# A change to a kernel

A Trainium2 kernel in raw Bass. Each change is traced through the code before it is run; then its result is given, and at the end why.

## The inputs

From the reference program:

~~~python
kernel_name = 'mk_gnn_resnorm_d2_gnn_r16_f9fbe6'
~~~

The reference program's inputs, by name, type and shape:

~~~text
x: float32 [6250, 256]
src: int32 [100000]
dst: int32 [100000]
edge_attr_194: float32 [100000, 194]
edge_weight: float32 [100000]
L0_gnn_W1: float32 [256, 256]
L0_gnn_b1: float32 [256]
L0_gnn_W2: float32 [256, 256]
L0_gnn_b2: float32 [256]
L1_gnn_Wq1: float32 [256, 256]
L1_gnn_bq1: float32 [256]
L1_gnn_Wk1: float32 [256, 256]
L1_gnn_bk1: float32 [256]
L1_gnn_Wv1: float32 [256, 256]
L1_gnn_bv1: float32 [256]
L1_gnn_We1: float32 [194, 256]
L1_gnn_Ws1: float32 [256, 256]
L1_gnn_bs1: float32 [256]
L1_gnn_Wq2: float32 [256, 256]
L1_gnn_bq2: float32 [256]
L1_gnn_Wk2: float32 [256, 256]
L1_gnn_bk2: float32 [256]
L1_gnn_Wv2: float32 [256, 256]
L1_gnn_bv2: float32 [256]
L1_gnn_We2: float32 [194, 256]
L1_gnn_Ws2: float32 [256, 256]
L1_gnn_bs2: float32 [256]
~~~

## The kernel

This version passes the check below.

~~~python
from contextlib import ExitStack
import numpy as np
import concourse.bass as bass
from concourse import mybir
P = 128
OWN = P - 1
D = 256
H = 4
C = D // H
KD = D // P
BATCH = 31
ROWS = 32
VALS = D + H
BIG = float(2.0 ** 100)
LEAKY = 0.2
NORM_EPS = 1e-12
LN_EPS = 1e-5
SUM_EPS = 1e-16
F32 = mybir.dt.float32
BF16 = mybir.dt.bfloat16
I32 = mybir.dt.int32
ALU = mybir.AluOpType
ACT = mybir.ActivationFunctionType
class Shapes:
    def __init__(self, nodes, edges, attrs):
        self.nodes, self.edges, self.attrs = nodes, edges, attrs
        self.tiles = -(-edges // OWN)
        self.blocks = -(-nodes // P)
        self.rows = self.blocks * P
        self.cols = self.tiles * OWN + 1
        self.ka = -(-attrs // 32) * 16
        self.front, self.behind = self.rows - 2, self.rows - 1
        assert nodes <= self.rows - 2
class Lane:
    def __init__(self, sem):
        self.sem, self.count, self.program, self.seen = sem, 0, [], {}
    def _add(self, build, after, sem, step):
        waits = []
        for mark in after:
            if mark is not None and self.seen.get(id(mark[0]), 0) < mark[1]:
                self.seen[id(mark[0])] = mark[1]
                waits.append(mark)
        self.program.append((waits, build, sem, step))
    def do(self, build, after=()):
        self._add(build, after, self.sem, 1)
        self.count += 1
        return self.sem, self.count
    def dma(self, build, slot, after=()):
        self._add(build, after, slot.sem, 16)
        slot.count += 16
        return slot.sem, slot.count
    def hold(self, after):
        self._add(None, after, None, 0)
    def play(self, eng):
        for waits, build, sem, step in self.program:
            for s, value in waits:
                eng.wait_ge(s, value)
            if build is not None:
                build(eng).then_inc(sem, step)
class Slot:
    def __init__(self, sem):
        self.sem, self.count = sem, 0
class Phase:
    def __init__(self, nc, name):
        self.nc, self.name, self.stack = nc, name, ExitStack()
    def __enter__(self):
        self.stack.__enter__()
        self.pe, self.dve, self.act, self.pool, self.sp = (
            Lane(self.sem(n)) for n in ("pe", "dve", "act", "pool", "sp"))
        return self
    def sb(self, name, shape, dtype=F32):
        return self.stack.enter_context(self.nc.sbuf_tensor(f"{self.name}_{name}", shape, dtype))
    def psum(self, name):
        return self.stack.enter_context(self.nc.psum_tensor(f"{self.name}_{name}", [P, 512], F32))
    def sem(self, name):
        return self.stack.enter_context(self.nc.semaphore(f"{self.name}_{name}_done"))
    def slots(self, name, n):
        return [Slot(self.sem(f"{name}{i}")) for i in range(n)]
    def __exit__(self, kind, *rest):
        if kind is None:
            with self.nc.Block() as block:
                for start, lane in ((block.tensor, self.pe), (block.vector, self.dve), (block.scalar, self.act),
                                    (block.gpsimd, self.pool), (block.sync, self.sp)):
                    start(lane.play)
        return self.stack.__exit__(kind, *rest)
def rows_of(table, index):
    return dict(in_=table, in_offset=bass.IndirectOffsetOnAxis(ap=index, axis=0))
def constants(nc, keep, t, s):
    k = {}
    def sb(name, shape, dtype=F32):
        k[name] = keep.enter_context(nc.sbuf_tensor(name, shape, dtype))
        return k[name]
    ident = sb("ident", [P, P])
    slot_of = sb("slot_of", [P, P])
    upto = sb("upto", [P, P])
    run_end = sb("run_end", [P, s.tiles])
    src = sb("src_sb", [P, s.tiles], I32)
    dst = sb("dst_sb", [P, s.tiles], I32)
    weight = sb("weight_sb", [P, s.tiles])
    last_row = sb("last_row", [P, s.blocks], I32)
    has_edge = sb("has_edge", [P, s.blocks])
    groups = -(-s.tiles // P)
    with Phase(nc, "setup") as ph:
        pe, dve, pool, sp = ph.pe, ph.dve, ph.pool, ph.sp
        load = ph.slots("load", 5)
        got_src = sp.dma(lambda e: e.dma_start(src[:], t["src_cols"]), load[0])
        got_dst = sp.dma(lambda e: e.dma_start(dst[:], t["dst_cols"]), load[0])
        got_w = sp.dma(lambda e: e.dma_start(weight[:], t["weight_cols"]), load[0])
        z = pool.do(lambda e: e.memset(ident[:], 0.0))
        m_id = pool.do(lambda e: e.affine_select(
            out=ident[:], in_=ident[:], compare_op=ALU.not_equal, fill=1.0, base=0,
            pattern=[[-1, P]], channel_multiplier=1), [z])
        iota = ph.sb("iota", [P, P])
        m_io = pool.do(lambda e: e.iota(iota[:], pattern=[[1, P]], base=0, channel_multiplier=0,
                                        allow_small_or_imprecise_dtypes=True))
        a = pool.do(lambda e: e.iota(slot_of[:], pattern=[[1, P]], base=0, channel_multiplier=0,
                                     allow_small_or_imprecise_dtypes=True))
        a = pool.do(lambda e: e.memset(slot_of[:, 0:1], float(P - 1)), [a])
        b = pool.do(lambda e: e.memset(upto[:], 1.0))
        b = pool.do(lambda e: e.affine_select(
            out=upto[:], in_=upto[:], compare_op=ALU.is_ge, fill=0.0, base=0,
            pattern=[[1, P]], channel_multiplier=-1), [b])
        b = pool.do(lambda e: e.memset(upto[:, 0:1], 1.0), [b])
        d_int = [ph.sb(f"d_int{i}", [P, P], I32) for i in range(2)]
        d_f = [ph.sb(f"d_f{i}", [P, P]) for i in range(2)]
        same = [ph.sb(f"same{i}", [P, P]) for i in range(2)]
        ends = [ph.sb(f"ends{i}", [P, P]) for i in range(2)]
        turned = ph.psum("turned")
        zero = [dve.do(lambda e, x=x: e.memset(x[:], 0.0)) for x in same + ends]
        same_m = zero[:2]
        copied = [None, None]
        pe_read = [zero[2], zero[3]]
        for g in range(groups):
            n, u = min(P, s.tiles - g * P), g % 2
            m = sp.dma(lambda e, g=g, n=n, u=u: e.dma_start(d_int[u][0:n, :], t["dst_rows"][g * P:g * P + n, :]),
                       load[1 + u], [copied[u]])
            m = copied[u] = dve.do(lambda e, n=n, u=u: e.tensor_copy(d_f[u][0:n, :], d_int[u][0:n, :]), [m, same_m[u]])
            m = same_m[u] = dve.do(lambda e, n=n, u=u: e.tensor_tensor(
                same[u][0:n, 0:P - 1], d_f[u][0:n, 1:P], d_f[u][0:n, 0:P - 1], ALU.is_equal), [m, same_m[u]])
            m = dve.do(lambda e, n=n, u=u: e.tensor_tensor_scan(
                ends[u][0:n, ::-1], same[u][0:n, ::-1], iota[0:n, ::-1], 0.0, ALU.mult, ALU.max),
                [m, m_io, pe_read[u]])
            m = pe_read[u] = pe.do(lambda e, n=n, u=u: e.transpose(
                turned[:, u * P:u * P + n], ends[u][0:n, :], ident[0:n, 0:n]), [m, m_id])
            dve.do(lambda e, g=g, n=n, u=u: e.tensor_copy(
                run_end[:, g * P:g * P + n], turned[:, u * P:u * P + n]), [m])
            pe_read[u] = (dve.sem, dve.count)
        sp.hold([got_src, got_dst, got_w])
    return k
def single_rows(nc, keep, t, s):
    batches = -(-s.tiles // BATCH)
    singles = keep.enter_context(nc.sbuf_tensor("singles", [1, batches, H * ROWS + 1], F32))
    with Phase(nc, "single") as ph:
        dve, sp = ph.dve, ph.sp
        ends = ph.sb("ends", [1, 2, s.tiles], I32)
        endf = ph.sb("endf", [1, 2, s.tiles])
        pen = ph.sb("pen", [1, s.tiles])
        load = ph.slots("load", 1)[0]
        sp.dma(lambda e: e.dma_start(ends[:, 0, :], t["dst_cols"][0:1, :]), load)
        m = sp.dma(lambda e: e.dma_start(ends[:, 1, :], t["dst_cols"][P - 1:P, :]), load)
        z = dve.do(lambda e: e.memset(singles[:], -BIG))
        m = dve.do(lambda e: e.tensor_copy(endf[:], ends[:]), [m])
        m = dve.do(lambda e: e.tensor_tensor(pen[:], endf[:, 0, :], endf[:, 1, :], ALU.not_equal), [m])
        m = dve.do(lambda e: e.tensor_scalar(pen[:], pen[:], -BIG, None, ALU.mult), [m])
        for j in range(batches):
            n = min(BATCH, s.tiles - j * BATCH)
            for h in range(H):
                dve.do(lambda e, j=j, n=n, h=h: e.tensor_copy(
                    singles[:, j, ROWS * h + 1:ROWS * h + 1 + n], pen[:, j * BATCH:j * BATCH + n]), [m, z])
    return singles
class RunSums:
    GROUP = 4
    def __init__(self, ph, k, s, width, table):
        self.ph, self.k, self.s, self.width, self.table = ph, k, s, width, table
        self.mask = ph.sb("run_mask", [P, 3, P])
        self.vals = ph.sb("vals", [P, 3, width])
        self.out = [ph.psum("sum0"), ph.psum("sum1")]
        self.rows = ph.sb("sum_rows", [P, 2, self.GROUP, width])
        self.stores = ph.slots("store", 2)
        self.product, self.evac, self.stored = {}, {}, {}
        self.view = table.rearrange("(t p) c -> p t c", p=P)
    def make_mask(self, i):
        k, u = self.k, i % 3
        return self.ph.dve.do(lambda e: e.scalar_tensor_tensor(
            self.mask[:, u, :], k["slot_of"][:], k["run_end"][:, i:i + 1], k["upto"][:], ALU.is_le, ALU.mult),
            [self.product.get(i - 3)])
    def carry(self, i, after, scale=None):
        act, dve, v = self.ph.act, self.ph.dve, self.vals
        w, u = self.width, i % 3
        if i == 0:
            return dve.do(lambda e: e.memset(v[0:1, u, :], 0.0), after)
        prev = self.out[(i - 1) % 2]
        if scale is None:
            return act.do(lambda e: e.activation(v[0:1, u, :], prev[0:1, 0:w], ACT.Copy),
                          after + [self.product[i - 1]])
        m = dve.do(lambda e: e.tensor_tensor(
            v[0:1, u, 0:D].rearrange("p (h c) -> p h c", h=H), prev[0:1, 0:D].rearrange("p (h c) -> p h c", h=H),
            scale.unsqueeze(2).to_broadcast([1, H, C]), ALU.mult), after + [self.product[i - 1]])
        return dve.do(lambda e: e.tensor_tensor(v[0:1, u, D:w], prev[0:1, D:w], scale, ALU.mult), [m])
    def sum(self, i, after):
        ph, w, u, grp = self.ph, self.width, i % 3, self.GROUP
        out = self.out[i % 2]
        self.product[i] = ph.pe.do(lambda e: e.matmul(
            out[:, 0:w], self.mask[:, u, :], self.vals[:, u, :], start=True, stop=True),
            after + [self.evac.get(i - 2)])
        g, q = i // grp, i % grp
        self.evac[i] = ph.act.do(lambda e: e.activation(
            self.rows[:, g % 2, q, :], out[:, 0:w], ACT.Copy), [self.product[i], self.stored.get(g - 2)])
        if q == grp - 1 or i == self.s.tiles - 1:
            self.stored[g] = ph.sp.dma(lambda e: e.dma_start(
                self.view[:, g * grp:g * grp + q + 1, :], self.rows[:, g % 2, 0:q + 1, :]),
                self.stores[g % 2], [self.evac[i]])
    def finish(self):
        self.ph.sp.hold([(x.sem, x.count) for x in self.stores])
def edge_pass_weighted(nc, k, t, s, table):
    with Phase(nc, "e0") as ph:
        pe, dve, act, pool, sp = ph.pe, ph.dve, ph.act, ph.pool, ph.sp
        NX = 6
        x = ph.sb("x", [P, NX, D])
        got = ph.slots("x", NX)
        sums = RunSums(ph, k, s, D, table)
        ident = k["ident"]
        load = ph.slots("load", 1)[0]
        num = ph.sb("num", [P, s.tiles], I32)
        part = ph.sb("part", [P, s.tiles], I32)
        hi = ph.sb("hi", [P, s.tiles])
        lo = ph.sb("lo", [P, s.tiles])
        iota = ph.sb("iota", [P, P], BF16)
        one_hi = ph.sb("one_hi", [P, 2, s.blocks], BF16)
        one_lo = ph.sb("one_lo", [P, 2, P], BF16)
        count = ph.psum("count")
        m = sp.dma(lambda e: e.dma_start(num[:], t["dst_next_cols"]), load)
        m1 = dve.do(lambda e: e.tensor_scalar(part[:], num[:], P.bit_length() - 1, None, ALU.arith_shift_right), [m])
        m_hi = dve.do(lambda e: e.tensor_copy(hi[:], part[:]), [m1])
        m2 = dve.do(lambda e: e.tensor_scalar(part[:], num[:], P - 1, None, ALU.bitwise_and), [m_hi])
        m_lo = dve.do(lambda e: e.tensor_copy(lo[:], part[:]), [m2])
        m_io = pool.do(lambda e: e.iota(iota[:], pattern=[[1, P]], base=0, channel_multiplier=0,
                                        allow_small_or_imprecise_dtypes=True))
        counted = {}
        weighted, carried = {}, {}
        mask = {}
        for i in range(s.tiles + 2):
            if i < s.tiles:
                u = i % NX
                m_x = pool.dma(lambda e, i=i, u=u: e.indirect_dma_start(
                    out=x[:, u, :], out_offset=None, **rows_of(t["x_rows"], k["src_sb"][:, i:i + 1])),
                    got[u], [weighted.get(i - NX)])
                mask[i] = sums.make_mask(i)
                m = dve.do(lambda e, i=i: e.tensor_scalar(one_lo[:, i % 2, :], iota[:], lo[:, i:i + 1], None, ALU.is_equal),
                           [m_lo, m_io, counted.get(i - 2)])
                m = dve.do(lambda e, i=i: e.tensor_scalar(one_hi[:, i % 2, :], iota[:, 0:s.blocks], hi[:, i:i + 1], None,
                                                          ALU.is_equal), [m_hi, counted.get(i - 2)])
                counted[i] = pe.do(lambda e, i=i: e.matmul(
                    count[0:s.blocks, 0:P], one_hi[:, i % 2, :], one_lo[:, i % 2, :],
                    start=(i == 0), stop=(i == s.tiles - 1)), [m])
                weighted[i] = act.do(lambda e, i=i, u=u: e.activation(
                    sums.vals[:, i % 3, :], x[:, u, :], ACT.Copy, scale=k["weight_sb"][:, i:i + 1]),
                    [m_x, sums.product.get(i - 3)])
                c = sums.carry(i, [weighted[i]])
                sums.sum(i, [mask[i], c])
        sums.finish()
        B = s.blocks
        cnt = ph.sb("cnt", [B, P])
        run = ph.sb("run", [B, P])
        before = ph.sb("before", [B, B])
        has = ph.sb("has", [B, P])
        base = ph.sb("base", [B, 1])
        small = ph.psum("small")
        m_b = pool.do(lambda e: e.memset(before[:], 1.0))
        m_b = pool.do(lambda e: e.affine_select(
            out=before[:], in_=before[:], compare_op=ALU.is_ge, fill=0.0, base=-1,
            pattern=[[1, B]], channel_multiplier=-1), [m_b])
        m = dve.do(lambda e: e.tensor_copy(cnt[:], count[0:B, 0:P]), [counted[s.tiles - 1]])
        m_has = dve.do(lambda e: e.tensor_scalar(has[:], cnt[:], 0.0, None, ALU.is_gt), [m])
        m = dve.do(lambda e: e.tensor_tensor_scan(run[:], cnt[:], cnt[:], 0.0, ALU.add, ALU.bypass), [m])
        m2 = pe.do(lambda e: e.matmul(small[0:B, 0:1], before[:], run[:, P - 1:P], start=True, stop=True), [m, m_b])
        m2 = dve.do(lambda e: e.tensor_copy(base[:], small[0:B, 0:1]), [m2])
        m = dve.do(lambda e: e.tensor_scalar(run[:], run[:], base[:, 0:1], -1.0, ALU.add, ALU.add), [m, m2])
        m = dve.do(lambda e: e.tensor_scalar(run[:], run[:], 0.0, None, ALU.max), [m])
        m = pe.do(lambda e: e.transpose(small[:, 128:128 + B], run[:], ident[0:B, 0:B]), [m, m2])
        m_has = pe.do(lambda e: e.transpose(small[:, 256:256 + B], has[:], ident[0:B, 0:B]), [m_has])
        dve.do(lambda e: e.tensor_copy(k["last_row"][:], small[:, 128:128 + B]), [m_has])
        dve.do(lambda e: e.tensor_copy(k["has_edge"][:], small[:, 256:256 + B]), [m_has])
def edge_pass_attention(nc, name, k, t, s, w_edge, kv_rows, q_rows, singles, table):
    CH = 8
    STEPS = 14
    LAG = BATCH + STEPS
    NV, NKV, NQ, NE = LAG + 4, 6, 6, 3
    ident = k["ident"]
    batches = -(-s.tiles // BATCH)
    T = s.tiles
    with Phase(nc, name) as ph:
        pe, dve, act, pool, sp = ph.pe, ph.dve, ph.act, ph.pool, ph.sp
        sums = RunSums(ph, k, s, VALS, table)
        we = ph.sb("we", [s.ka, 2, D])
        ea = ph.sb("ea", [s.ka, NE, 2, CH * OWN + 1])
        kv = ph.sb("kv", [P, NKV, 2, D])
        q = ph.sb("q", [P, NQ, D])
        kj = ph.sb("kj", [P, 2, D])
        vj = ph.sb("vj", [P, NV, D])
        logit = ph.sb("logit", [P, 2, H, ROWS])
        ex = ph.sb("ex", [P, 2, H, ROWS])
        pe_e = [ph.psum("e0"), ph.psum("e1")]
        flat, back, small = ph.psum("flat"), ph.psum("back"), ph.psum("small")
        d_int = ph.sb("d_int", [P, 2, P], I32)
        d_f = ph.sb("d_f", [P, P])
        pen = ph.sb("pen", [P, 2, P + 1])
        lr = ph.sb("lr", [P, 2, P])
        fw = ph.sb("fw", [P, P])
        mx = ph.sb("mx", [P, P])
        ends = ph.sb("ends", [P, 2])
        RW = H * ROWS
        row_f = ph.sb("row_f", [1, RW + 2])
        row_b = ph.sb("row_b", [1, RW + 2])
        out_f = ph.sb("out_f", [1, RW + 2])
        out_b = ph.sb("out_b", [1, RW + 2])
        old = ph.sb("old", [1, H])
        scale = ph.sb("scale", [1, 2, H])
        got_kv, got_q, got_ea, got_d = (ph.slots(n, c) for n, c in (("kv", NKV), ("q", NQ), ("ea", NE), ("d", 2)))
        w_slot = ph.slots("w", 1)[0]
        got_w = sp.dma(lambda e: e.dma_start(we[:], w_edge), w_slot)
        z0 = dve.do(lambda e: e.memset(logit[:], 0.0))
        z1 = dve.do(lambda e: e.memset(pen[:], 0.0))
        z2 = dve.do(lambda e: e.memset(row_f[:], -BIG))
        z3 = dve.do(lambda e: e.memset(out_f[:], -BIG))
        z4 = dve.do(lambda e: e.memset(out_b[:], -BIG))
        z5 = dve.do(lambda e: e.memset(old[:], -BIG))
        ea_mark, ea_read, e_done = {}, {}, {}
        kj_read, v_written, v_read, dots = {}, {}, {}, {}
        turned, ex_ready, scaled = {}, {}, {}
        st = {}
        pen_read, lr_read, ex_read = {}, {}, {}
        def load_attrs(c):
            n = min(CH, T - c * CH) * OWN + 1
            ea_mark[c] = sp.dma(lambda e: e.dma_start(
                ea[:, c % NE, :, 0:n], t["attr_cols"][:, :, c * CH * OWN:c * CH * OWN + n]),
                got_ea[c % NE], [ea_read.get(c - NE)])
        def gather(i):
            u, w = i % NKV, i % NQ
            st["kv", i] = pool.dma(lambda e: e.indirect_dma_start(
                out=kv[:, u, :, :].rearrange("p a d -> p (a d)"), out_offset=None,
                **rows_of(kv_rows, k["src_sb"][:, i:i + 1])), got_kv[u], [v_written.get(i - NKV), kj_read.get(i - NKV)])
            st["q", i] = pool.dma(lambda e: e.indirect_dma_start(
                out=q[:, w, :], out_offset=None, **rows_of(q_rows, k["dst_sb"][:, i:i + 1])),
                got_q[w], [dots.get(i - NQ)])
        def logits(i):
            c, off = i // CH, (i % CH) * OWN
            for a in range(2):
                m = pe.do(lambda e, a=a: e.matmul(
                    pe_e[i % 2][:, 0:D], ea[:, c % NE, a, off:off + P], we[:, a, :], start=(a == 0), stop=(a == 1)),
                    [ea_mark[c], got_w, v_written.get(i - 2), kj_read.get(i - 2)])
            ea_read[c] = m
            j, r = i // BATCH, i % BATCH + 1
            mk = kj_read[i] = dve.do(lambda e: e.tensor_tensor(
                kj[:, i % 2, :], kv[:, i % NKV, 0, :], pe_e[i % 2][:, 0:D], ALU.add), [st["kv", i], m, dots.get(i - 2)])
            v_written[i] = dve.do(lambda e: e.tensor_tensor(
                vj[:, i % NV, :], kv[:, i % NKV, 1, :], pe_e[i % 2][:, 0:D], ALU.add), [v_read.get(i - NV)])
            for h in range(H):
                hs = slice(h * C, h * C + C)
                m = dve.do(lambda e, h=h, hs=hs: e.tensor_tensor_reduce(
                    kj[:, i % 2, hs], kj[:, i % 2, hs], q[:, i % NQ, hs], 1.0, 0.0, ALU.mult, ALU.add,
                    logit[:, j % 2, h, r:r + 1]), [mk, st["q", i], z0, turned.get(j - 2)])
            dots[i] = m
        def penalties(j):
            n = min(BATCH, T - j * BATCH)
            for h in range(H):
                m = sp.dma(lambda e, h=h: e.dma_start(
                    d_int[ROWS * h + 1:ROWS * h + 1 + n, j % 2, :], t["dst_rows"][j * BATCH:j * BATCH + n, :]),
                    got_d[j % 2], [st.get(("d", j - 2)), st["dz"]])
            m = st["d", j] = dve.do(lambda e: e.tensor_copy(d_f[:], d_int[:, j % 2, :]), [m, st.get(("ne", j - 1))])
            m = st["ne", j] = dve.do(lambda e: e.tensor_tensor(
                pen[:, j % 2, 1:P], d_f[:, 1:P], d_f[:, 0:P - 1], ALU.not_equal), [m, z1, pen_read.get(j - 2)])
            st["pen", j] = dve.do(lambda e: e.tensor_scalar(
                pen[:, j % 2, 1:P], pen[:, j % 2, 1:P], -BIG, None, ALU.mult), [m])
        st["dz"] = dve.do(lambda e: e.memset(d_int[:], 0))
        def forward(out, data, j, initial, after):
            return dve.do(lambda e: e.tensor_tensor_scan(
                out[:], pen[:, j % 2, 0:P], data, initial, ALU.add, ALU.max), after)
        def backward(out, data, j, initial, after):
            return dve.do(lambda e: e.tensor_tensor_scan(
                out[:, ::-1], pen[:, j % 2, 1:P + 1][:, ::-1], data[:, ::-1], initial, ALU.add, ALU.max), after)
        def setup_step(j, step):
            n = min(BATCH, T - j * BATCH)
            last = j * BATCH + n - 1
            lrj = lr[:, j % 2, :]
            if step == 0:
                m = turned[j] = pe.do(lambda e: e.transpose(
                    flat[:, 0:P], logit[:, j % 2, :, :].rearrange("p h r -> p (h r)"), ident[:]),
                    [dots[last], st.get("lr")])
                st["lr"] = act.do(lambda e: e.activation(
                    lrj, flat[:, 0:P], ACT.Copy, scale=1.0 / float(np.sqrt(C))), [m, lr_read.get(j - 2)])
            elif step == 1:
                m = forward(fw, lrj, j, -BIG, [st["lr"], st["pen", j], st.get("mx")])
                st["mx0"] = backward(mx, fw[:], j, -BIG, [m, st.get("exd"), st.get("edge_rows")])
            elif step == 2:
                m = pe.do(lambda e: e.transpose(small[0:1, 0:RW], mx[:, P - 1:P], ident[:]), [st["mx0"], st.get("small")])
                st["firsts"] = pe.do(lambda e: e.transpose(small[0:1, RW:2 * RW], mx[:, 0:1], ident[:]), [m])
            elif step == 3:
                both = []
                z = [z2, dve.do(lambda e: e.memset(row_b[:], -BIG), [st.get("outs")])]
                for row, at in ((row_f, 0), (row_b, RW)):
                    both.append(dve.do(lambda e, row=row, at=at: e.tensor_copy(
                        row[:, 1:1 + RW].rearrange("p (h r) -> p h r", h=H)[:, :, 1:1 + n],
                        small[0:1, at:at + RW].rearrange("p (h r) -> p h r", h=H)[:, :, 1:1 + n]),
                        [st["firsts"], st.get("outs"), st.get("old"), *z]))
                both.append(dve.do(lambda e: e.tensor_tensor_scan(
                    out_f[:, 1:1 + RW], singles[:, j, 0:RW], row_f[:, 1:1 + RW], -BIG, ALU.add, ALU.max),
                    [*both, z3, st.get("across")]))
                st["outs"] = dve.do(lambda e: e.tensor_tensor_scan(
                    out_b[:, 1:2 + RW][:, ::-1], singles[:, j, :][:, ::-1], row_b[:, 1:2 + RW][:, ::-1], -BIG,
                    ALU.add, ALU.max), [*both, z4])
                st["fs"] = both[-1]
            elif step == 4:
                m = pe.do(lambda e: e.transpose(back[:, P:P + 1], out_f[0:1, 0:RW], ident[0:1, 0:1]),
                          [st["outs"], st["fs"], st.get("ends"), st.get("exc")])
                st["across"] = pe.do(lambda e: e.transpose(back[:, P + 1:P + 2], out_b[0:1, 2:2 + RW], ident[0:1, 0:1]), [m])
            elif step == 5:
                st["ends"] = dve.do(lambda e: e.tensor_copy(ends[:], back[:, P:P + 2]), [st["across"], st.get("mx")])
                m = forward(fw, lrj, j, ends[:, 0:1], [st["ends"], st["mx0"]])
                st["mx"] = pen_read[j] = backward(mx, fw[:], j, ends[:, 1:2], [m, st["firsts"]])
            elif step == 6:
                m = st["exd"] = lr_read[j] = dve.do(
                    lambda e: e.tensor_tensor(lrj, lrj, mx[:], ALU.subtract), [st["mx"]])
                lr_read[j] = st["exp"] = act.do(lambda e: e.activation(lrj, lrj, ACT.Exp), [m])
                m = pe.do(lambda e: e.transpose(small[0:1, 0:RW], mx[:, 0:1], ident[:]), [st["mx"], *[st["outs"]]])
                st["edge_rows"] = pe.do(lambda e: e.transpose(small[0:1, RW:2 * RW], mx[:, P - 1:P], ident[:]), [m])
            elif step == 7:
                m = pe.do(lambda e: e.transpose(back[:, 0:P], lrj, ident[:]), [st["exp"], st.get("exc"), st["ends"]])
                lr_read[j] = m
                st["exc"] = ex_ready[j] = act.do(lambda e: e.activation(
                    ex[:, j % 2, :, :].rearrange("p h r -> p (h r)"), back[:, 0:P], ACT.Copy), [m, ex_read.get(j - 2)])
                first = small[0:1, 0:RW].rearrange("p (h r) -> p h r", h=H)[:, :, 1]
                final = small[0:1, RW:2 * RW].rearrange("p (h r) -> p h r", h=H)[:, :, n]
                m = dve.do(lambda e: e.tensor_tensor(scale[:, j % 2, :], old[:], first, ALU.subtract),
                           [st["edge_rows"], z5, scaled.get(j - 2), st.get("old")])
                st["scale", j] = act.do(lambda e: e.activation(scale[:, j % 2, :], scale[:, j % 2, :], ACT.Exp), [m])
                m = dve.do(lambda e: e.tensor_copy(old[:], final), [m])
                st["small"] = st["old"] = dve.do(lambda e: e.tensor_copy(
                    row_f[:, 1:1 + RW].rearrange("p (h r) -> p h r", h=H)[:, :, 0], final), [m, st["fs"]])
        def weigh_and_sum(i):
            j, r, u = i // BATCH, i % BATCH + 1, i % 3
            ww = ex[:, j % 2, :, r]
            m_mask = sums.make_mask(i)
            m_v = v_read[i] = dve.do(lambda e: e.tensor_tensor(
                sums.vals[:, u, 0:D].rearrange("p (h c) -> p h c", h=H),
                vj[:, i % NV, :].rearrange("p (h c) -> p h c", h=H),
                ww.unsqueeze(2).to_broadcast([P, H, C]), ALU.mult),
                [ex_ready[j], v_written[i], sums.product.get(i - 3)])
            m_w = act.do(lambda e: e.activation(sums.vals[:, u, D:VALS], ww, ACT.Copy), [sums.product.get(i - 3), ex_ready[j]])
            ex_read[j] = m_w
            if r == 1 and i > 0:
                m_c = scaled[j] = sums.carry(i, [m_v, m_w, st["scale", j]], scale=scale[:, j % 2, :])
            else:
                m_c = sums.carry(i, [m_v, m_w])
            ex_read[j] = m_c if r == 1 else m_w
            sums.sum(i, [m_mask, m_v, m_w, m_c])
        for c in range(NE - 1):
            load_attrs(c)
        todo, begin = {}, 0
        for j in range(batches):
            begin = max(min(T, (j + 1) * BATCH), begin + 8)
            for step in range(8):
                todo.setdefault(begin + step, []).append((j, step))
        AHEAD = 4
        for i in range(AHEAD):
            gather(i)
        for i in range(T + LAG):
            if i < T:
                if i % CH == 0 and i // CH + NE - 1 < -(-T // CH):
                    load_attrs(i // CH + NE - 1)
                if i % BATCH == 0:
                    penalties(i // BATCH)
                if i + AHEAD < T:
                    gather(i + AHEAD)
                logits(i)
            for j, step in todo.get(i, ()):
                setup_step(j, step)
            if 0 <= i - LAG < T:
                weigh_and_sum(i - LAG)
        sums.finish()
class NodeTools:
    def __init__(self, ph, k):
        self.ph, self.k = ph, k
        self.stats = ph.sb("stats", [P, 2, 6])
        self.mv = ph.sb("mv", [P, 2, 2])
        self.rs = ph.sb("rs", [P, 2])
        self.eps = ph.sb("eps", [P, 1])
        self.eps_ok = ph.dve.do(lambda e: e.memset(self.eps[:], LN_EPS))
        self.read = {}
    def layernorm(self, b, out, x, after):
        dve, act, u = self.ph.dve, self.ph.act, b % 2
        m = dve.do(lambda e: e.bn_stats(self.stats[:, u, :], x), [*after, self.read.get(b - 2)])
        m1 = dve.do(lambda e: e.bn_aggr(self.mv[:, u, :], self.stats[:, u, :]), [m])
        m = act.do(lambda e: e.activation(self.rs[:, u:u + 1], self.mv[:, u, 1:2], ACT.Sqrt, bias=self.eps[:, 0:1]),
                   [m1, self.eps_ok])
        m = dve.do(lambda e: e.reciprocal(self.rs[:, u:u + 1], self.rs[:, u:u + 1]), [m])
        self.read[b] = dve.do(lambda e: e.tensor_scalar(
            out, x, self.mv[:, u, 0:1], self.rs[:, u:u + 1], ALU.subtract, ALU.mult), [m, m1])
        return self.read[b]
class Turn:
    def __init__(self, ph, k, name):
        self.ph, self.k = ph, k
        self.psum = ph.psum(f"{name}_turn")
        self.cols = ph.sb(f"{name}_cols", [P, 2, KD, P])
        self.copied, self.used = {}, {}
    def __call__(self, b, x, after):
        ph, u = self.ph, b % 2
        for a in range(KD):
            m = ph.pe.do(lambda e, a=a: e.transpose(
                self.psum[:, a * P:(a + 1) * P], x[:, a * P:(a + 1) * P], self.k["ident"][:]),
                [*after, self.copied.get(b - 1)])
        self.copied[b] = ph.act.do(lambda e: e.activation(
            self.cols[:, u, :, :].rearrange("p a n -> p (a n)"), self.psum[:, 0:KD * P], ACT.Copy),
            [m, self.used.get(b - 2)])
        return self.copied[b]
class Project:
    def __init__(self, ph, k, s, t, conv, turn, tables):
        self.ph, self.turn, self.tables = ph, turn, tables
        self.w = ph.sb("w_proj", [P, KD, 4 * D])
        self.bias = ph.sb("b_proj", [P, 4 * D])
        self.psum = [ph.psum("proj0"), ph.psum("proj1")]
        self.rows = ph.sb("proj_rows", [P, 2, 4 * D])
        self.stores = ph.slots("proj", 2)
        load = ph.slots("proj_w", 1)[0]
        ph.sp.dma(lambda e: e.dma_start(self.w[:], t[f"w_proj{conv}"]), load)
        self.got = ph.sp.dma(lambda e: e.dma_start(self.bias[:], t[f"b_proj{conv}"].to_broadcast([P, 4 * D])), load)
        self.added, self.stored = {}, {}
    def __call__(self, b, cols_ready):
        ph, u = self.ph, b % 2
        kv, qs = self.tables
        for half in range(2):
            cs = slice(half * 2 * D, (half + 1) * 2 * D)
            for a in range(KD):
                m = ph.pe.do(lambda e, a=a, cs=cs, half=half: e.matmul(
                    self.psum[half][:, 0:2 * D], self.turn.cols[:, u, a, :], self.w[:, a, cs],
                    start=(a == 0), stop=(a == KD - 1)), [cols_ready, self.got, self.added.get((b - 1, half))])
            self.turn.used[b] = m
            self.added[b, half] = ph.dve.do(lambda e, cs=cs, half=half: e.tensor_tensor(
                self.rows[:, u, cs], self.psum[half][:, 0:2 * D], self.bias[:, cs], ALU.add),
                [m, self.stored.get(b - 2)])
        r = slice(b * P, (b + 1) * P)
        ph.sp.dma(lambda e: e.dma_start(kv[r, :], self.rows[:, u, 0:2 * D]), self.stores[u], [self.added[b, 0]])
        ph.sp.dma(lambda e: e.dma_start(qs[0][r, :], self.rows[:, u, 2 * D:3 * D]), self.stores[u], [self.added[b, 1]])
        self.stored[b] = ph.sp.dma(lambda e: e.dma_start(qs[1][r, :], self.rows[:, u, 3 * D:4 * D]), self.stores[u])
    def finish(self):
        self.ph.sp.hold([(x.sem, x.count) for x in self.stores])
def gather_sums(ph, k, s, width, table, n=3):
    buf = ph.sb("agg", [P, n, width])
    slots = ph.slots("agg", n)
    marks, read = {}, {}
    def fetch(b):
        if b < s.blocks:
            marks[b] = ph.pool.dma(lambda e: e.indirect_dma_start(
                out=buf[:, b % n, :], out_offset=None, **rows_of(table, k["last_row"][:, b:b + 1])),
                slots[b % n], [read.get(b - n)])
    return buf, marks, read, fetch
def node_pass_resnorm(nc, k, t, s, sums_table, x1_table, tables):
    with Phase(nc, "n0") as ph:
        pe, dve, act, sp = ph.pe, ph.dve, ph.act, ph.sp
        tools = NodeTools(ph, k)
        agg, agg_got, agg_read, fetch = gather_sums(ph, k, s, D, sums_table)
        w12 = ph.sb("w12", [P, 2, KD, D])
        bias = ph.sb("bias", [P, 2, D])
        NX = 4
        x = ph.sb("x", [P, NX, D])
        xt = ph.sb("xt", [P, NX, KD, P])
        y = ph.sb("y", [P, 2, D])
        nb = ph.sb("nb", [P, 2, D])
        o = ph.sb("o", [P, 2, D])
        o2 = ph.sb("o2", [P, 2, D])
        x1 = ph.sb("x1", [P, 3, D])
        ss = ph.sb("ss", [P, 2])
        lin = [ph.psum("lin0"), ph.psum("lin1")]
        turn_y, turn_x = Turn(ph, k, "y"), Turn(ph, k, "x")
        project = Project(ph, k, s, t, 1, turn_x, tables)
        load_w = ph.slots("w", 1)[0]
        sp.dma(lambda e: e.dma_start(w12[:, 0, :, :], t["w1"]), load_w)
        sp.dma(lambda e: e.dma_start(w12[:, 1, :, :], t["w2"]), load_w)
        sp.dma(lambda e: e.dma_start(bias[:, 0, :], t["b1"].to_broadcast([P, D])), load_w)
        m_w = sp.dma(lambda e: e.dma_start(bias[:, 1, :], t["b2"].to_broadcast([P, D])), load_w)
        m_bias = dve.do(lambda e: e.tensor_tensor(bias[:, 0, :], bias[:, 0, :], bias[:, 1, :], ALU.add), [m_w])
        got_x, stores = ph.slots("x", NX), ph.slots("x1", 3)
        x_mark, x_read, lin_read, lin_done, x1_done, x1_stored, o_read = {}, {}, {}, {}, {}, {}, {}
        def load(b):
            if b < s.blocks:
                u = b % NX
                sp.dma(lambda e: e.dma_start(x[:, u, :], t["x_rows"][b * P:(b + 1) * P, :]), got_x[u],
                       [x_read.get(b - NX), lin_done.get(b - NX)])
                x_mark[b] = sp.dma(lambda e: e.dma_start(xt[:, u, :, :], t["x_cols"][:, :, b * P:(b + 1) * P]), got_x[u])
                fetch(b)
        def first(b):
            u, v = b % 2, b % 3
            m = dve.do(lambda e: e.tensor_scalar(nb[:, u, :], agg[:, v, :], k["has_edge"][:, b:b + 1], None, ALU.mult),
                       [agg_got[b]])
            agg_read[b] = m
            m1 = dve.do(lambda e: e.tensor_tensor(y[:, u, :], nb[:, u, :], x[:, b % NX, :], ALU.mult), [m, x_mark[b], turn_y.copied.get(b - 2)])
            m1 = dve.do(lambda e: e.tensor_tensor(y[:, u, :], y[:, u, :], nb[:, u, :], ALU.add), [m1])
            cols = turn_y(b, y[:, u, :], [m1])
            for a in range(KD):
                pe.do(lambda e, a=a: e.matmul(lin[u][:, 0:D], xt[:, b % NX, a, :], w12[:, 0, a, :], start=(a == 0), stop=False),
                      [x_mark[b], m_w, lin_read.get(b - 2)])
            for a in range(KD):
                m = pe.do(lambda e, a=a: e.matmul(lin[u][:, 0:D], turn_y.cols[:, u, a, :], w12[:, 1, a, :],
                                                  start=False, stop=(a == KD - 1)), [cols])
            lin_done[b] = turn_y.used[b] = m
        def second(b):
            u, v = b % 2, b % 3
            m = lin_read[b] = dve.do(lambda e: e.tensor_tensor(o[:, u, :], lin[u][:, 0:D], bias[:, 0, :], ALU.add),
                                     [lin_done[b], m_bias, o_read.get(b - 2)])
            m = dve.do(lambda e: e.scalar_tensor_tensor(
                o2[:, u, :], o[:, u, :], LEAKY, o[:, u, :], ALU.mult, ALU.max), [m, o_read.get(b - 2)])
            q = act.do(lambda e: e.activation(o[:, u, :], o2[:, u, :], ACT.Square, accum_out=ss[:, u:u + 1]), [m])
            q = act.do(lambda e: e.activation(ss[:, u:u + 1], ss[:, u:u + 1], ACT.Sqrt), [q])
            q = dve.do(lambda e: e.tensor_scalar(ss[:, u:u + 1], ss[:, u:u + 1], NORM_EPS, None, ALU.max), [q])
            q = dve.do(lambda e: e.reciprocal(ss[:, u:u + 1], ss[:, u:u + 1]), [q])
            m = x_read[b] = dve.do(lambda e: e.scalar_tensor_tensor(
                o[:, u, :], o2[:, u, :], ss[:, u:u + 1], x[:, b % NX, :], ALU.mult, ALU.add), [q])
            m = x1_done[b] = o_read[b] = tools.layernorm(b, x1[:, v, :], o[:, u, :], [m, x1_stored.get(b - 3), turn_x.copied.get(b - 3)])
            x1_stored[b] = sp.dma(lambda e: e.dma_start(x1_table[b * P:(b + 1) * P, :], x1[:, v, :]), stores[v], [m])
        for b in range(2):
            load(b)
        for b in range(s.blocks + 2):
            load(b + 2)
            if b < s.blocks:
                first(b)
            if 0 <= b - 1 < s.blocks:
                second(b - 1)
            if 0 <= b - 2:
                project(b - 2, turn_x(b - 2, x1[:, (b - 2) % 3, :], [x1_done[b - 2]]))
        project.finish()
        sp.hold([(x.sem, x.count) for x in stores])
def conv_rows(ph, k, s, sums_table, skip_table):
    agg, agg_got, agg_read, fetch = gather_sums(ph, k, s, VALS, sums_table)
    skip = ph.sb("skip", [P, 3, D])
    got = ph.slots("skip", 3)
    rec = ph.sb("rec", [P, 2, H])
    rows = ph.sb("rows", [P, 2, D])
    marks, read, used = {}, {}, {}
    def load(b):
        if b < s.blocks:
            fetch(b)
            marks[b] = ph.sp.dma(lambda e: e.dma_start(skip[:, b % 3, :], skip_table[b * P:(b + 1) * P, :]),
                                 got[b % 3], [read.get(b - 3)])
    def rows_ready(b):
        dve, u, v = ph.dve, b % 2, b % 3
        m = dve.do(lambda e: e.tensor_scalar(rec[:, u, :], agg[:, v, D:VALS], SUM_EPS, None, ALU.add), [agg_got[b]])
        m = dve.do(lambda e: e.reciprocal(rec[:, u, :], rec[:, u, :]), [m])
        m = dve.do(lambda e: e.tensor_scalar(rec[:, u, :], rec[:, u, :], k["has_edge"][:, b:b + 1], None, ALU.mult), [m])
        m = agg_read[b] = dve.do(lambda e: e.tensor_tensor(
            rows[:, u, :].rearrange("p (h c) -> p h c", h=H), agg[:, v, 0:D].rearrange("p (h c) -> p h c", h=H),
            rec[:, u, :].unsqueeze(2).to_broadcast([P, H, C]), ALU.mult), [m, used.get(b - 2)])
        m = read[b] = dve.do(lambda e: e.tensor_tensor(rows[:, u, :], rows[:, u, :], skip[:, v, :], ALU.add), [m, marks[b]])
        return m
    return load, rows, rows_ready, used
def node_pass_hidden(nc, k, t, s, sums_table, skip_table, tables):
    with Phase(nc, "n1") as ph:
        load, rows, rows_ready, used = conv_rows(ph, k, s, sums_table, skip_table)
        turn = Turn(ph, k, "h")
        project = Project(ph, k, s, t, 2, turn, tables)
        done = {}
        for b in range(2):
            load(b)
        for b in range(s.blocks + 1):
            load(b + 2)
            if b < s.blocks:
                m = rows_ready(b)
                done[b] = ph.dve.do(lambda e, b=b: e.tensor_scalar(
                    rows[:, b % 2, :], rows[:, b % 2, :], 0.0, None, ALU.max), [m])
            if b >= 1:
                used[b - 1] = turn(b - 1, rows[:, (b - 1) % 2, :], [done[b - 1]])
                project(b - 1, used[b - 1])
        project.finish()
def node_pass_last(nc, k, t, s, sums_table, skip_table, x1_table, out):
    with Phase(nc, "n2") as ph:
        tools = NodeTools(ph, k)
        load, rows, rows_ready, used = conv_rows(ph, k, s, sums_table, skip_table)
        x1 = ph.sb("x1", [P, 3, D])
        y = ph.sb("y", [P, 2, D])
        got, stores = ph.slots("x1", 3), ph.slots("out", 2)
        marks, read, stored = {}, {}, {}
        def load_all(b):
            load(b)
            if b < s.blocks:
                marks[b] = ph.sp.dma(lambda e: e.dma_start(x1[:, b % 3, :], x1_table[b * P:(b + 1) * P, :]),
                                     got[b % 3], [read.get(b - 3)])
        for b in range(2):
            load_all(b)
        for b in range(s.blocks):
            load_all(b + 2)
            u, n = b % 2, min(P, s.nodes - b * P)
            m = rows_ready(b)
            m = read[b] = ph.dve.do(lambda e, b=b, u=u: e.tensor_tensor(
                rows[:, u, :], rows[:, u, :], x1[:, b % 3, :], ALU.add), [m, marks[b]])
            m = used[b] = tools.layernorm(b, y[:, u, :], rows[:, u, :], [m, stored.get(b - 2)])
            stored[b] = ph.sp.dma(lambda e, b=b, u=u, n=n: e.dma_start(out[b * P:b * P + n, :], y[0:n, u, :]),
                                  stores[u], [m])
        ph.sp.hold([(x.sem, x.count) for x in stores])
def build(nc, t, s, out):
    def scratch(name, shape):
        return nc.dram_tensor(name, shape, F32, kind="Internal").ap()
    slots = s.tiles * P
    sums0 = scratch("sums0", [slots, D])
    sums = [scratch(f"sums{c}", [slots, VALS]) for c in (1, 2)]
    x1 = scratch("x1_rows", [s.rows, D])
    kv = [scratch(f"kv{c}", [s.rows, 2 * D]) for c in (1, 2)]
    q = [scratch(f"q{c}", [s.rows, D]) for c in (1, 2)]
    skip = [scratch(f"skip{c}", [s.rows, D]) for c in (1, 2)]
    with ExitStack() as keep:
        k = constants(nc, keep, t, s)
        singles = single_rows(nc, keep, t, s)
        edge_pass_weighted(nc, k, t, s, sums0)
        node_pass_resnorm(nc, k, t, s, sums0, x1, (kv[0], (q[0], skip[0])))
        edge_pass_attention(nc, "e1", k, t, s, t["w_edge1"], kv[0], q[0], singles, sums[0])
        node_pass_hidden(nc, k, t, s, sums[0], skip[0], (kv[1], (q[1], skip[1])))
        edge_pass_attention(nc, "e2", k, t, s, t["w_edge2"], kv[1], q[1], singles, sums[1])
        node_pass_last(nc, k, t, s, sums[1], skip[1], x1, out)
def lay_out(x, src, dst, edge_attr_194, edge_weight, L0_gnn_W1, L0_gnn_b1, L0_gnn_W2, L0_gnn_b2, **conv):
    n, e, f = x.shape[0], src.shape[0], edge_attr_194.shape[1]
    s = Shapes(n, e, f)
    def slots(a, front, behind):
        line = np.full(s.cols, behind, a.dtype)
        line[0], line[1:1 + e] = front, a
        return np.ascontiguousarray(line[np.arange(s.tiles)[:, None] * OWN + np.arange(P)[None, :]])
    def halves(w, rows):
        full = np.zeros((rows * -(-w.shape[0] // rows), w.shape[1]), w.dtype)
        full[:w.shape[0]] = w
        return np.ascontiguousarray(full.reshape(-1, rows, w.shape[1]).transpose(1, 0, 2))
    dst_rows = slots(dst, s.front, s.behind)
    dst_next = dst_rows.copy()
    dst_next[:, 0] = dst_rows[:, 1]
    x_rows = np.zeros((s.rows, x.shape[1]), x.dtype)
    x_rows[:n] = x
    attr = np.zeros((2 * s.ka, s.cols), edge_attr_194.dtype)
    attr[:f, 1:1 + e] = edge_attr_194.T
    t = {
        "dst_rows": dst_rows,
        "dst_cols": np.ascontiguousarray(dst_rows.T),
        "dst_next_cols": np.ascontiguousarray(dst_next.T),
        "src_cols": np.ascontiguousarray(slots(src, 0, 0).T),
        "weight_cols": np.ascontiguousarray(slots(edge_weight, 0, 0).T),
        "x_rows": x_rows,
        "x_cols": halves(x_rows.T, P),
        "attr_cols": np.ascontiguousarray(attr.reshape(2, s.ka, s.cols).transpose(1, 0, 2)),
        "w1": halves(L0_gnn_W1.T, P), "w2": halves(L0_gnn_W2.T, P),
        "b1": L0_gnn_b1[None, :], "b2": L0_gnn_b2[None, :],
    }
    for c in (1, 2):
        g = lambda name: conv[f"L1_gnn_{name}{c}"]
        t[f"w_proj{c}"] = halves(np.concatenate([g("Wk"), g("Wv"), g("Wq"), g("Ws")], axis=1), P)
        t[f"b_proj{c}"] = np.concatenate([g("bk"), g("bv"), g("bq"), g("bs")])[None, :]
        t[f"w_edge{c}"] = halves(g("We"), s.ka)
    return s, {name: np.ascontiguousarray(a) for name, a in t.items()}
def kernel(**inputs):
    import concourse.bacc as _bacc
    from concourse.bass_utils import run_bass_kernel_spmd as _run
    s, arrays = lay_out(**{name: np.asarray(a) for name, a in inputs.items()})
    nc = _bacc.Bacc("TRN2", target_bir_lowering=False, num_devices=1)
    t = {name: nc.dram_tensor(name, a.shape, mybir.dt.from_np(a.dtype), kind="ExternalInput").ap()
         for name, a in arrays.items()}
    out = nc.dram_tensor("out", (s.nodes, D), F32, kind="ExternalOutput").ap()
    build(nc, t, s, out)
    r = _run(nc, [arrays], core_ids=[0])
    return r.results[0]["out"]
~~~

## The check

Each version is built for the chip and then run in the instruction-level simulator with its race detector on. The run must end, and the outputs must be finite and agree with the reference within bounds. A version can fail by a data race, a semaphore race, a deadlock, NaN or inf, wrong values, a read of memory that it has not written, or a refusal by the build. The simulator fills memory that was never written with NaN and refuses most reads of bytes that still belong to an earlier tile.

## Change 1, to the kernel above

~~~diff
--- before.py
+++ after.py
@@ -170,39 +170,41 @@
     return singles
 class RunSums:
     GROUP = 4
+    RING = 4
     def __init__(self, ph, k, s, width, table):
         self.ph, self.k, self.s, self.width, self.table = ph, k, s, width, table
-        self.mask = ph.sb("run_mask", [P, 3, P])
-        self.vals = ph.sb("vals", [P, 3, width])
+        self.mask = ph.sb("run_mask", [P, self.RING, P])
+        self.vals = ph.sb("vals", [P, self.RING, width])
         self.out = [ph.psum("sum0"), ph.psum("sum1")]
         self.rows = ph.sb("sum_rows", [P, 2, self.GROUP, width])
         self.stores = ph.slots("store", 2)
         self.product, self.evac, self.stored = {}, {}, {}
         self.view = table.rearrange("(t p) c -> p t c", p=P)
     def make_mask(self, i):
-        k, u = self.k, i % 3
+        k, u = self.k, i % self.RING
         return self.ph.dve.do(lambda e: e.scalar_tensor_tensor(
             self.mask[:, u, :], k["slot_of"][:], k["run_end"][:, i:i + 1], k["upto"][:], ALU.is_le, ALU.mult),
-            [self.product.get(i - 3)])
+            [self.product.get(i - self.RING)])
     def carry(self, i, after, scale=None):
         act, dve, v = self.ph.act, self.ph.dve, self.vals
-        w, u = self.width, i % 3
+        w, u = self.width, i % self.RING
         if i == 0:
             return dve.do(lambda e: e.memset(v[0:1, u, :], 0.0), after)
         prev = self.out[(i - 1) % 2]
+        m = act.do(lambda e: e.activation(v[0:1, u, :], prev[0:1, 0:w], ACT.Copy), after + [self.product[i - 1]])
         if scale is None:
-            return act.do(lambda e: e.activation(v[0:1, u, :], prev[0:1, 0:w], ACT.Copy),
-                          after + [self.product[i - 1]])
-        m = dve.do(lambda e: e.tensor_tensor(
-            v[0:1, u, 0:D].rearrange("p (h c) -> p h c", h=H), prev[0:1, 0:D].rearrange("p (h c) -> p h c", h=H),
-            scale.unsqueeze(2).to_broadcast([1, H, C]), ALU.mult), after + [self.product[i - 1]])
-        return dve.do(lambda e: e.tensor_tensor(v[0:1, u, D:w], prev[0:1, D:w], scale, ALU.mult), [m])
+            return m
+        row = v[0:1, u, 0:D].rearrange("p (h c) -> p h c", h=H)
+        m = dve.do(lambda e: e.tensor_tensor(row, row, scale.unsqueeze(2).to_broadcast([1, H, C]), ALU.mult), [m])
+        return dve.do(lambda e: e.tensor_tensor(v[0:1, u, D:w], v[0:1, u, D:w], scale, ALU.mult), [m])
     def sum(self, i, after):
-        ph, w, u, grp = self.ph, self.width, i % 3, self.GROUP
+        ph, w, u = self.ph, self.width, i % self.RING
         out = self.out[i % 2]
         self.product[i] = ph.pe.do(lambda e: e.matmul(
             out[:, 0:w], self.mask[:, u, :], self.vals[:, u, :], start=True, stop=True),
             after + [self.evac.get(i - 2)])
+    def keep(self, i):
+        ph, w, grp, out = self.ph, self.width, self.GROUP, self.out[i % 2]
         g, q = i // grp, i % grp
         self.evac[i] = ph.act.do(lambda e: e.activation(
             self.rows[:, g % 2, q, :], out[:, 0:w], ACT.Copy), [self.product[i], self.stored.get(g - 2)])
@@ -239,6 +241,7 @@
         counted = {}
         weighted, carried = {}, {}
         mask = {}
+        R = sums.RING
         for i in range(s.tiles + 2):
             if i < s.tiles:
                 u = i % NX
@@ -253,11 +256,14 @@
                 counted[i] = pe.do(lambda e, i=i: e.matmul(
                     count[0:s.blocks, 0:P], one_hi[:, i % 2, :], one_lo[:, i % 2, :],
                     start=(i == 0), stop=(i == s.tiles - 1)), [m])
-                weighted[i] = act.do(lambda e, i=i, u=u: e.activation(
-                    sums.vals[:, i % 3, :], x[:, u, :], ACT.Copy, scale=k["weight_sb"][:, i:i + 1]),
-                    [m_x, sums.product.get(i - 3)])
-                c = sums.carry(i, [weighted[i]])
-                sums.sum(i, [mask[i], c])
+                weighted[i] = dve.do(lambda e, i=i, u=u: e.tensor_scalar(
+                    sums.vals[:, i % R, :], x[:, u, :], k["weight_sb"][:, i:i + 1], None, ALU.mult),
+                    [m_x, sums.product.get(i - R)])
+            if 0 <= i - 1 < s.tiles:
+                c = sums.carry(i - 1, [weighted[i - 1]])
+                sums.sum(i - 1, [mask[i - 1], c])
+            if 0 <= i - 2:
+                sums.keep(i - 2)
         sums.finish()
         B = s.blocks
         cnt = ph.sb("cnt", [B, P])
@@ -343,14 +349,16 @@
             st["q", i] = pool.dma(lambda e: e.indirect_dma_start(
                 out=q[:, w, :], out_offset=None, **rows_of(q_rows, k["dst_sb"][:, i:i + 1])),
                 got_q[w], [dots.get(i - NQ)])
-        def logits(i):
+        edge_done = {}
+        def edge_product(i):
             c, off = i // CH, (i % CH) * OWN
             for a in range(2):
                 m = pe.do(lambda e, a=a: e.matmul(
                     pe_e[i % 2][:, 0:D], ea[:, c % NE, a, off:off + P], we[:, a, :], start=(a == 0), stop=(a == 1)),
                     [ea_mark[c], got_w, v_written.get(i - 2), kj_read.get(i - 2)])
-            ea_read[c] = m
-            j, r = i // BATCH, i % BATCH + 1
+            ea_read[c] = edge_done[i] = m
+        def logits(i):
+            m, j, r = edge_done[i], i // BATCH, i % BATCH + 1
             mk = kj_read[i] = dve.do(lambda e: e.tensor_tensor(
                 kj[:, i % 2, :], kv[:, i % NKV, 0, :], pe_e[i % 2][:, 0:D], ALU.add), [st["kv", i], m, dots.get(i - 2)])
             v_written[i] = dve.do(lambda e: e.tensor_tensor(
@@ -437,23 +445,25 @@
                 m = dve.do(lambda e: e.tensor_copy(old[:], final), [m])
                 st["small"] = st["old"] = dve.do(lambda e: e.tensor_copy(
                     row_f[:, 1:1 + RW].rearrange("p (h r) -> p h r", h=H)[:, :, 0], final), [m, st["fs"]])
-        def weigh_and_sum(i):
-            j, r, u = i // BATCH, i % BATCH + 1, i % 3
+        m_mask, m_w = {}, {}
+        def weigh(i):
+            j, r, u = i // BATCH, i % BATCH + 1, i % sums.RING
             ww = ex[:, j % 2, :, r]
-            m_mask = sums.make_mask(i)
-            m_v = v_read[i] = dve.do(lambda e: e.tensor_tensor(
+            m_mask[i] = sums.make_mask(i)
+            v_read[i] = dve.do(lambda e: e.tensor_tensor(
                 sums.vals[:, u, 0:D].rearrange("p (h c) -> p h c", h=H),
                 vj[:, i % NV, :].rearrange("p (h c) -> p h c", h=H),
                 ww.unsqueeze(2).to_broadcast([P, H, C]), ALU.mult),
-                [ex_ready[j], v_written[i], sums.product.get(i - 3)])
-            m_w = act.do(lambda e: e.activation(sums.vals[:, u, D:VALS], ww, ACT.Copy), [sums.product.get(i - 3), ex_ready[j]])
-            ex_read[j] = m_w
-            if r == 1 and i > 0:
-                m_c = scaled[j] = sums.carry(i, [m_v, m_w, st["scale", j]], scale=scale[:, j % 2, :])
+                [ex_ready[j], v_written[i], sums.product.get(i - sums.RING)])
+            m_w[i] = ex_read[j] = act.do(lambda e: e.activation(
+                sums.vals[:, u, D:VALS], ww, ACT.Copy), [sums.product.get(i - sums.RING), v_read[i]])
+        def sum_up(i):
+            j = i // BATCH
+            if i % BATCH == 0 and i > 0:
+                m = scaled[j] = sums.carry(i, [v_read[i], m_w[i], st["scale", j]], scale=scale[:, j % 2, :])
             else:
-                m_c = sums.carry(i, [m_v, m_w])
-            ex_read[j] = m_c if r == 1 else m_w
-            sums.sum(i, [m_mask, m_v, m_w, m_c])
+                m = sums.carry(i, [v_read[i], m_w[i]])
+            sums.sum(i, [m_mask[i], m])
         for c in range(NE - 1):
             load_attrs(c)
         todo, begin = {}, 0
@@ -464,7 +474,8 @@
         AHEAD = 4
         for i in range(AHEAD):
             gather(i)
-        for i in range(T + LAG):
+        edge_product(0)
+        for i in range(T + LAG + 2):
             if i < T:
                 if i % CH == 0 and i // CH + NE - 1 < -(-T // CH):
                     load_attrs(i // CH + NE - 1)
@@ -472,11 +483,17 @@
                     penalties(i // BATCH)
                 if i + AHEAD < T:
                     gather(i + AHEAD)
+                if i + 1 < T:
+                    edge_product(i + 1)
                 logits(i)
             for j, step in todo.get(i, ()):
                 setup_step(j, step)
             if 0 <= i - LAG < T:
-                weigh_and_sum(i - LAG)
+                weigh(i - LAG)
+            if 0 <= i - LAG - 1 < T:
+                sum_up(i - LAG - 1)
+            if 0 <= i - LAG - 2:
+                sums.keep(i - LAG - 2)
         sums.finish()
 class NodeTools:
     def __init__(self, ph, k):
~~~

### Trace

1. Hunks in order.
- `RunSums`: `mask` and `vals` get 4 slots (`RING`). The scaled `carry` becomes an ACT copy from PSUM `prev` and an in-place DVE scaling in SBUF. The evacuation into `rows` and the store move to `keep`.
- `edge_pass_weighted`: `weighted` moves from ACT to DVE. `carry`/`sum` run at i-1 and `keep` at i-2.
- `logits` is split: `edge_product` writes `pe_e[i % 2]`, reads `ea[:, c % NE]`, and sets `ea_read[c]`.
- `weigh_and_sum` is split into `weigh` and `sum_up`. `m_w` waits on `v_read[i]`, and `ex_read[j]` is always `m_w`.
- Main loop: `edge_product(0)` comes before the loop and `edge_product(i + 1)` before `logits(i)`. The loop gets two more trips.

2. Weighted pass by hand, T tiles.
- Trip 0: mask 0, weighted 0.
- Trip 1: mask 1, weighted 1, carry 0 (DVE memset), product 0 into `sum0`.
- Trip 2: carry 1 (ACT reads `sum0`), product 1 into `sum1`, keep 0.
- Trip 3: carry 2 reads `sum1`, product 2 into `sum0`, keep 1.

Does `self.evac.get(i - 2)` exist when `sum(i)` is traced? At trip 3, `sum(2)` needs `evac[0]`, made in trip 2, so it does. In general sum(k) is traced at trip k+1 and evac[k-2] at trip k. The last trip T+1 runs `keep(T-1)`, which holds the final store (`i == self.s.tiles - 1`).

3. Banks `sum0`/`sum1`. Product k overwrites the bank of product k-2. Its readers are carry(k-1) and evac[k-2], both on ACT. The ACT order is carry(k-1), evac(k-2), carry(k), so the ACT count of evac[k-2] lies above that of carry(k-1). The wait on `evac.get(i - 2)` therefore covers both readers. DVE no longer reads these banks, so no two engines meet there.

4. Ring slots. At trip 4, mask 4 and weighted 4 rewrite slot 0 and wait on `product.get(0)`, traced in trip 1. The ACT write of `vals[0:1, 0]` by carry 0 or carry k precedes product k through `c`. Carry k waits on `weighted[k]`, and product k waits on `mask[k]` and `c`, so the full `vals` slot is ordered before the matmul. The gather into `x[:, u]` still waits on `weighted.get(i - NX)`, now a DVE mark. The new `tensor_scalar` has fp32 SBUF operands and a `[P, 1]` pointer scalar `weight_sb[:, i:i + 1]`, which is legal on DVE.

5. Is there a cycle in the weighted pass? DVE at trip i waits on product(i-4) and counted(i-2), both traced earlier. Every mark names an instruction traced before its waiter, and each lane plays in trace order. The earliest unfinished instruction can always run, so no deadlock forms.

6. `rows` and stores. `keep` keeps `self.stored.get(g - 2)`, and keeps are traced in ascending order. With g = 2, `stored[0]` was made at keep(3), ahead of keep(8). Each store slot has one DMA in flight, since stored[g] waits on evac, which waited on stored[g-2].

7. Attention sums. `weigh(k)` is traced at trip k+45, `sum_up(k)` at k+46 and `keep(k)` at k+47, the same spacing as step 2.
- For k > 0 the carry waits on `v_read[i]` and `m_w[i]`, and the product waits on the carry.
- For k = 0 the DVE memset waits on both.
- `m_w` lost its direct `ex_ready[j]` wait, but `v_read[i]` carries it, and `ex_ready[j]` is an earlier ACT instruction.
- `ex_read[j]` ends as the last `m_w` of batch j, which follows the last `v_read`. Batch 0 is last weighed at trip 30+45 = 75. Step 7 of batch 2 comes at 93+7 = 100 for a full batch. With a short third batch (T = 63), begin is max(63, 70) = 70 and step 7 comes at 77. Both lie after 75.
- `scaled[j]` for j = 1 is traced at trip 77, and batch 3's step 7 comes at 94+7 = 101 or later.

8. Scaled carry. ACT copies `prev[0:1, 0:w]` after product i-1. The DVE multiplies wait on `[m]` in a chain, and `st["scale", j]` reaches them through the copy's `after`. All operands sit on partition 0 of SBUF, so both inputs start in one quadrant. The values equal the old product. `vj` with NV = 49 is unchanged: `v_read.get(i - 49)` is traced at trip i-4.

9. `pe_e` banks. At trip i, `edge_product(i + 1)` waits on `v_written.get(i - 1)` and `kj_read.get(i - 1)`, both from trip i-1. It writes bank (i+1)%2 while DVE reads bank i%2, a different bank. At trip 7, `edge_product(8)` needs `ea_mark[1]`, made by the prologue `for c in range(NE - 1)`. At trip 15, `ea_mark[2]` comes from trip 0. All names exist.

10. Does the refill of `ea` wait for the last reader? The load waits on `ea_read.get(c - NE)` with NE = 3.
- Trip 0: `load_attrs(2)`, slot 2, no earlier reader.
- Trip 8: `load_attrs(3)` writes slot 0 and takes `ea_read[0]`. Chunk 0 is tiles 0 to 7, and `edge_product(7)` was traced at trip 6, so `ea_read[0]` is the last matmul on slot 0. The product traced at trip 7 set `ea_read[1]`.
- Trip 16: `load_attrs(4)` writes slot 1 and takes `ea_read[1]` from `edge_product(15)` at trip 14.

The lookahead only moves these reads earlier, so the wait holds. The Trainium skill, PSUM — Partial Sum Buffer, states that matmuls complete in program order, so the last mark covers the chunk.

11. Did dropping the DVE read of `prev` or moving `keep` remove a wait that ACT relied on? The old scaled carry left product(k+1) ordered after the DVE read through `m_c`; that read is gone. In the new order, carry(k) on ACT reads the bank of product k-1 after `self.product[i - 1]`, and evac(k-1) waits on the same mark. Meanwhile PE writes product k into the other bank. Product k+1 waits for evac(k-1), as in step 3.

12. Row 0 of `vals`, slot reuse. `v_read[k+4]` on DVE rewrites slot u after product k, which waited for carry k's last write. In the scaled case that is the second DVE multiply. Its ACT predecessor finished before the first multiply started. The first multiply writes columns 0:256 and the second 256:260.

13. Last trips. The loop ends at i = T+LAG+1, where `keep(T-1)` runs. The guard `0 <= i - LAG - 2` never exceeds T-1. `sum_up(T-1)` runs one trip before, and `finish` holds on both store counts. Setup steps keep their trips and still precede the `weigh` that reads `ex_ready[j]`.

14. Space. One more slot adds 512 B of mask and 1040 B of vals per partition. The growth is small, and no PSUM tensor is added.

15. Weighing. No step found an unordered access, a cycle or a changed value. The riskiest new access is the matmul into `self.out[i % 2]` with the evacuation now a trip later. It is closed by `after + [self.evac.get(i - 2)]`, whose mark exists when `sum(i)` is traced. The next riskiest is the ACT read of `ex` in `m_w`, closed through `v_read[i]`. The version is expected to pass.

Verdict before the run: it passes the check (chance of passing: 85 in 100).

### Result

The version passed the check.

## Why change 1 passed

A near version failed with a data race:

~~~text
PsumBankConflict: PSUM bank conflict (core 0): Activation READ(e1_sum0) and the earlier DVE READ(e1_sum0) both use PSUM bank 0, partitions 0-31, and nothing orders them: the earlier instruction is DVE instruction #4885 and engine Activation is only synchronized with DVE instructions through #4884.
Prior Instruction I-25537 : DVE TensorTensor wait:S[e1_pe_done]>=203 out=[dt.float32@e1_vals_set+780:[[1040, 1], [1, 256]]] in=[dt.float32@e1_sum0_set:[[512, 1], [1, 256]], dt.float32@e1_scale_set+4:[[8, 1], [1, 4], [0, 64]]] op=AluOpType.mult  update:S[e1_dve_done]++1
[cut]
~~~

From that version to this one:

~~~diff
--- before.py
+++ after.py
@@ -192,11 +192,10 @@
             return dve.do(lambda e: e.memset(v[0:1, u, :], 0.0), after)
         prev = self.out[(i - 1) % 2]
+        m = act.do(lambda e: e.activation(v[0:1, u, :], prev[0:1, 0:w], ACT.Copy), after + [self.product[i - 1]])
         if scale is None:
-            return act.do(lambda e: e.activation(v[0:1, u, :], prev[0:1, 0:w], ACT.Copy),
-                          after + [self.product[i - 1]])
-        m = dve.do(lambda e: e.tensor_tensor(
-            v[0:1, u, 0:D].rearrange("p (h c) -> p h c", h=H), prev[0:1, 0:D].rearrange("p (h c) -> p h c", h=H),
-            scale.unsqueeze(2).to_broadcast([1, H, C]), ALU.mult), after + [self.product[i - 1]])
-        return dve.do(lambda e: e.tensor_tensor(v[0:1, u, D:w], prev[0:1, D:w], scale, ALU.mult), [m])
+            return m
+        row = v[0:1, u, 0:D].rearrange("p (h c) -> p h c", h=H)
+        m = dve.do(lambda e: e.tensor_tensor(row, row, scale.unsqueeze(2).to_broadcast([1, H, C]), ALU.mult), [m])
+        return dve.do(lambda e: e.tensor_tensor(v[0:1, u, D:w], v[0:1, u, D:w], scale, ALU.mult), [m])
     def sum(self, i, after):
         ph, w, u = self.ph, self.width, i % self.RING
~~~

`keep` is now traced after the next tile's `carry`, so the evacuation of a sum bank follows the carry's read of it and waits only on `[self.product[i], self.stored.get(g - 2)]`. That is safe because the read of `prev[0:1, 0:w]` is an ACT copy in every case, and the scaling runs in place on `v` in SBUF. DVE never touches `sum0` or `sum1`.

In the near version the scaled carry read `prev` on DVE. I-25537 fits tile 31: `e1_vals_set+780` is slot 3 of width 260, `e1_scale_set+4` is batch 1, and `prev` is `sum0`, from product 30. The ACT reader is cut from the message; it is likely the evacuation in `keep(30)`, traced later in the same trip 77. ACT knew DVE only through #4884, likely `v_read[32]` by way of `m_w[32]`, and the read was #4885.

The rule comes from the Trainium skill, PSUM — Partial Sum Buffer: two engines on one bank and quadrant collide, reads against reads included. The message agrees.

The same DVE lines stand in the original kernel. There the previous tile's evacuation came before `m_w` on ACT, and the carry waited on `m_w`. Nothing here was run on a chip.

The trace in hindsight. Step 3 decided it: "DVE no longer reads these banks". Step 15 ranked the matmul into `self.out[i % 2]` riskiest; the near version failed on the two readers of that bank.

Step 4: "The ACT write of `vals[0:1, 0]` by carry 0" is false; carry 0 is a DVE `memset`. Product 0 still waits on it through `c`.

Step 7: "batch 3's step 7 comes at 94+7 = 101" is false; with T = 94, begin is max(94, 93+8) = 101, so step 7 comes at 108 at the earliest, still after trip 77.

The trace left no doubt open, and no step rested on left-out lines or a guess.

To carry over. When a PSUM evacuation is moved later in a software pipeline, list every reader of that bank by engine, the rare branches included. Check that readers on different engines are still ordered by a wait, since two reads of one bank and quadrant also conflict.
